# A change to a kernel

A Trainium2 kernel in raw Bass. Each change is traced through the code before it is run; then its result is given, and at the end why.

## The inputs

From the reference program:

~~~python
kernel_name = 'mk_decoder_postln_d1_seqx_r4_4f0264'
~~~

The reference program's inputs, by name, type and shape:

~~~text
x: float32 [1, 2048, 256]
ctx_1024: float32 [1, 1601, 256]
L0_attn_rotation_params: float32 [16, 16]
L0_attn_entangle_params: float32 [16, 16]
L0_xattn_Wq: float32 [256, 256]
L0_xattn_bq: float32 [256]
L0_xattn_Wk: float32 [256, 256]
L0_xattn_bk: float32 [256]
L0_xattn_Wv: float32 [256, 256]
L0_xattn_bv: float32 [256]
L0_xattn_Wo: float32 [256, 256]
L0_xattn_bo: float32 [256]
L0_ffn_weight_q: int8 [256, 256]
L0_ffn_weight_scale: float32 [256]
L0_ffn_bias: float32 [256]
~~~

## The kernel

This version passes the check below. Parts that the changes do not touch are left out, as marked.

~~~python
from contextlib import ExitStack
import math
import numpy as np
import concourse.bass as bass
# ... lines 5 to 10 stand in the diff
ACT = mybir.ActivationFunctionType
AX = mybir.AxisListType
L, D, H, DH = 2048, 256, 16, 16
NT = L // P
# ... lines 15 to 24 stand in the diff
NF = 9
EPS = 1e-5
TOPK = int(2 * math.log(L))
# ... lines 28 to 36 stand in the diff
    a, b = np.arange(P), np.arange(P)
    ang = 2 * np.pi * ((a[:, None, None] * (f1[None, :, None] + 16 * b[None, None, :])) % L) / L
    c, s = np.cos(ang), np.sin(ang)
    t1 = np.stack([c, s, -s], axis=2)
    t2 = np.stack([c.transpose(2, 1, 0), s.transpose(2, 1, 0)], axis=2)
    wt = np.where((f1 == 0) | (f1 == 8), 1.0, 2.0)
    ang16 = 2 * np.pi * ((f1[:, None] * np.arange(16)[None, :]) % 16) / 16
    w16 = np.stack([np.cos(ang16), -np.sin(ang16)], 1) * wt[:, None, None] / (L * D)
    e16 = np.stack([np.cos(ang16), np.sin(ang16)], 1) * wt[:, None, None] / L
    sgn = np.where(a < 64, 1.0, -1.0)
    sel = np.zeros((P, 68))
    for g in range(4):
        sel[32 * g + np.arange(17), 17 * g + np.arange(17)] = 1
    f = np.float32
    return {
        "tab_fwd": t1.astype(f), "tab_inv": t2.astype(f),
        "tab_w16": np.ascontiguousarray(w16.reshape(18, 16)).astype(f),
        "tab_e16": np.ascontiguousarray(e16.transpose(2, 0, 1).reshape(16, 18)).astype(f),
        "tab_sign": np.stack([sgn, -sgn], 1).astype(f),
        "tab_select": np.concatenate([np.eye(P), sel], 1).astype(f),
    }
def decoder_layer(nc, A, out):
    ctx = ExitStack()
    base = (nc.sbuf_base + 31) // 32 * 32
    KB = 1024
    names = [0]
    def sb(off, shape, dt=F32):
        names[0] += 1
# ... lines 65 to 83 stand in the diff
    sum_junk = sb(O_V + 2 * KB, [P, LC], BF16)
    bias_b = sb(O_V, [P, 2 * D])
    bias_row = sb(O_T2 + 8 * KB, [1, 2 * D])
# ... lines 87 to 95 stand in the diff
    kv = sb(O_KV, [P, NT, 2 * D])
    kvy = sb(O_SP, [P, 16, 2 * D])
    tab_fwd = sb(O_T1, [P, NF, 3, P])
    tab_inv = sb(O_T2, [P, NF, 2, P])
    mid = Region(O_FR, O_FR + 16 * KB)
    attn = [sb(O_V + KB * b, [P, NT, DH]) for b in range(RING)]
    bo_b, ws_b, fb_b = mid([P, D]), mid([P, D]), mid([P, D])
    wffn_int8, wffn = mid([P, CT, D], I8), mid([P, CT, D], BF16)
# ... lines 104 to 107 left out
    nbias = mid([P, NT])
    mv, rstd, expo = mid([P, NT, 2]), mid([P, NT]), mid([P, NT])
    stats = mid([P, NT, 2, 6])
# ... lines 111 to 126 stand in the diff
    y1 = sb(O_P, [P, 16, D])
    scr1 = sb(O_Y, [P, 16, D])
    c_row = sb(O_OSB, [1, L])
    junk = sb(O_OSB + 8 * KB, [P, 2, D])
    c2_row, e_row, w_row = (sb(o, [1, L]) for o in (O_Y, O_X, O_X + 8 * KB))
    gtmp = sb(O_OSB, [P, 2, 2, P])
    c_big = sb(O_OSB, [P, 8, D])
    z = sb(O_SP, [P, NF, 2, D])
    zs_a, zs_b = sb(O_SP + 18 * KB, [P, 14, D]), sb(O_X, [P, 16, D])
    x2 = sb(O_Y, [P, NT, D])
    x2b = sb(O_KV, [P, NT, D])
    TILE_OF = [0, 8] + [t for n in range(1, 8) for t in (n, 16 - n)]
    GROUPS = 4
    xq = sb(O_KV + 16 * KB, [P, 4, D])
    xqc = sb(O_KV + 20 * KB, [P, 4, D])
    xqb = sb(O_KV + 24 * KB, [P, NT, D], BF16)
    xqT = sb(O_KV + 32 * KB, [P, NT, D], BF16)
    y3 = sb(O_SP, [P, NT, D])
    x3 = sb(O_X, [P, NT, D])
    ps = ctx.enter_context(nc.psum_tensor("ps", [P, 8, CHUNK], F32))
    mx_ps = [ps[:, 0:2, :], ps[:, 2:4, :]]
    def ex_bank(c, wide):
# ... lines 149 to 157 stand in the diff
            sems[name] = ctx.enter_context(nc.semaphore(name))
        return sems[name]
    HALF = L // 2
    PIECES = [(0, 0, slice(0, HALF)), (1, 0, slice(0, HALF)), (0, 0, slice(HALF, L)), (1, 0, slice(HALF, L)),
              (0, 1, slice(0, L)), (1, 1, slice(0, L))]
    CTX_BANKS = (4, 5, 7)
    kq_loaded = [S(f"kq_loaded{b}") for b in range(RING)]
    m_rows = [S(f"m_rows{b}") for b in range(RING)]
    parts_out = [S(f"parts_out{c}") for c in range(CT)]
# ... lines 167 to 170 left out
    slot = [zs_a[:, n, :] for n in range(14)] + [zs_b[:, n, :] for n in range(16)]
    F1, F2, G1, G3, SA1, SA2, SB1, SB2 = slot[22:30]
    O = {4: c_big[:, 4, :], 1: y1[:, 4, :], 2: y1[:, 5, :], 3: y1[:, 6, :], 5: y1[:, 7, :], 6: y1[:, 8, :], 7: y1[:, 9, :]}
# ... lines 174 to 186 stand in the diff
            sp.dma_start(xT[:, 0, HALF * n:HALF * n + HALF], A["xT"][0:P, HALF * n:HALF * n + HALF])\
              .then_inc(S(f"xT_in{n}"), 16)
        sp.dma_start(weights[:, :, :], A["weights"].rearrange("(g p) n -> p g n", p=P)).then_inc(S("weights_in"), 16)
# ... lines 190 to 225 stand in the diff
        sp.dma_start(wffn_int8[:, :, :], A["wffnT_bytes"].bitcast(I8).rearrange("(c p) n -> p c n", p=P))\
          .then_inc(S("late_in"), 16)
        assert len(late) + 1 == LATE_LOADS
        sp.wait_ge(S("kv_ps"), NCT)
        sp.wait_ge(S("csum_ready"), CT)
# ... lines 231 to 247 stand in the diff
        sp.wait_ge(S("w_ready"), 1)
        sp.dma_start(w_tiles[:, :], w_row[0:1, :].rearrange("p (t i) -> p t i", i=P)).then_inc(S("w_turned"), 16)
        o_v = out.rearrange("(n p) c -> p n c", p=P)
        stores = 0
        for k in range(GROUPS):
            sp.wait_ge(S("x3_ready"), min(4 * k + 4, NT - 2))
            if k == GROUPS - 1:
                sp.wait_ge(S("x3_last"), 2)
            tiles = sorted(TILE_OF[4 * k:4 * k + 4])
            while tiles:
                n = 2 if len(tiles) > 1 and tiles[1] == tiles[0] + 1 else 1
                r = slice(tiles[0], tiles[0] + n)
                sp.dma_start(o_v[:, r, :], x3[:, r, :]).then_inc(S("stored"), 16)
                stores, tiles = stores + 1, tiles[n:]
        sp.wait_ge(S("stored"), 16 * stores)
    @block.tensor
    def _(pe):
        pe.sem_inc(S("quads_done"), 2)
        pe.wait_ge(S("weights_in"), 16)
        pe.wait_ge(S("cols_in"), 16)
        for e in range(CT):
            for half, (wl, wr) in enumerate(((wkT, wqT), (wvT, wo))):
                for c in range(CT):
                    pe.matmul(ps[:, 4 + e, half * D:(half + 1) * D], wl[:, c, e * P:(e + 1) * P], wr[:, c, :],
                              start=(c == 0), stop=(c == CT - 1))
        for half, (bl, wr) in enumerate(((bkc, wqT), (bvc, wo))):
            for c in range(CT):
                pe.matmul(ps[0:1, 7, half * D:(half + 1) * D], bl[:, c:c + 1], wr[:, c, :],
                          start=(c == 0), stop=(c == CT - 1))
        for e in range(CT):
            for c in range(CT):
                pe.matmul(ps[:, 6, e:e + 1], wkT[:, c, e * P:(e + 1) * P], bqc[:, c:c + 1],
                          start=(c == 0), stop=(c == CT - 1))
        for c in range(CT):
            last = pe.matmul(ps[0:1, 6, 4:5], bkc[:, c:c + 1], bqc[:, c:c + 1], start=(c == 0), stop=(c == CT - 1))
        last.then_inc(S("fold_ps"), 1)
        def context(n):
            t, half, c = n // 4, n // 2 % 2, n % 2
# ... lines 286 to 294 left out
            last = pe.matmul(ps[0:m, CTX_BANKS[t % 3], half * D:(half + 1) * D], ctxT[:, c, t * P:t * P + m],
                             ab[:, c, half * D:(half + 1) * D], start=(c == 0), stop=(c == CT - 1))
            if n % 4 == 3:
                last.then_inc(S("kv_ps"), 1)
# ... lines 299 to 311 stand in the diff
                pe.wait_ge(S("probs_ready"), e + 1)
            elif j == 0:
# ... lines 314 to 326 stand in the diff
            last.then_inc(S("quads_done"), 1)
        def turn_out(h, bank):
            pe.wait_ge(S("o_copied"), h + 1)
            for s in range(4):
                last = pe.matmul(out_t[bank][:, s, :, :], o_sb[bank][:, s * P:(s + 1) * P], sel[:, :],
# ... lines 332 to 334 left out
        for use in range(2 * AHEAD):
            g, half = use // 2, use % 2
            if use == 0:
                pe.wait_ge(S("first_loaded"), 16 * 12)
            if g == UNITS and half == 0:
                pe.wait_ge(kq_loaded[1], 16 * LOADS)
            maxima(g // UNITS, half, g % UNITS, use)
            while use >= FIRST and done < 4 * NCT and done * (2 * UNITS + 2 - FIRST) < (use + 1 - FIRST) * 4 * NCT:
                context(done)
                done += 1
            if use == 2 * UNITS + 1:
                pe.wait_ge(S("consts_in"), 32)
                pe.wait_ge(S("fold_sb"), 6)
# ... lines 348 to 363 stand in the diff
                if more:
                    for c in range(4 if wide else 2):
                        scores(it, n + 1, c, wide)
                if j == 0:
                    pe.wait_ge(S("v_ready"), h + 1)
                values(it, n)
                if more and not wide:
                    scores(it, n + 1, 2)
                    scores(it, n + 1, 3)
                if j == 13 and (not last or hb + 1 < count):
# ... lines 374 to 382 stand in the diff
                if j == UNITS - 1:
                    turn_out(h, hb % 2)
# ... lines 385 to 392 stand in the diff
            pe.matmul(re, tab_fwd[:, f, 0, :], yr, start=True, stop=not odd)
            if odd:
                pe.matmul(re, tab_fwd[:, f, 2, :], src[:, SLOT_I[f], cols], start=False, stop=True)
# ... lines 396 to 401 left out
        pe.wait_ge(S("mx_free"), 2 * H * UNITS + 2)
        pe.wait_ge(S("csum_ready"), CT)
        for c in range(CT):
            last = pe.matmul(ps[0:1, 3, 0:1], csum[:, c:c + 1], gvec[:, c:c + 1], start=(c == 0), stop=(c == CT - 1))
        last.then_inc(S("fold_ps"), 1)
        for n, f in enumerate(X_ORDER):
# ... lines 408 to 411 left out
            forward(kvy, slice(0, D), f, ps[:, n % 4, 0:D], ps[:, n % 4, D:2 * D]).then_inc(S("kf_ps"), 1)
        pe.wait_ge(S("probs_ready"), H * 64 + 2)
        pe.wait_ge(S("attn_ready"), H + 1)
        for n, f in enumerate(X_ORDER):
            if f == 0:
                pe.wait_ge(S("y1_first"), 1)
            elif f == 4:
                pe.wait_ge(S("y1_four"), 1)
            elif f == 1:
                pe.wait_ge(S("y1_odd"), 1)
            elif f == 2:
# ... lines 423 to 425 left out
            elif n == 8:
                pe.wait_ge(S("prod_done"), 2)
            b = (4 + n) % 8
            forward(y1, slice(0, D), f, ps[:, b, 0:D], ps[:, b, D:2 * D]).then_inc(S("x1f_ps"), 1)
# ... lines 430 to 434 left out
        pe.transpose(ps[0:18, 1, 0:P], u_sb[:, :], ident[:, :]).then_inc(S("u_ps"), 1)
        pe.wait_ge(S("u_sb"), 2)
        pe.matmul(ps[0:16, 2, 0:P], w16[:, :], uT[:, :], start=True, stop=True).then_inc(S("corr_ps"), 1)
        for n, f in enumerate(F_ORDER):
# ... lines 439 to 441 left out
            forward(kvy, slice(D, 2 * D), f, ps[:, b, 0:D], ps[:, b, D:2 * D]).then_inc(S("vf_ps"), 1)
# ... lines 443 to 451 left out
        for n, f in enumerate(F_ORDER):
# ... lines 453 to 467 left out
        for k in range(GROUPS):
            pe.wait_ge(S("xqb_ready"), k + 1)
            for n in range(4):
                for c in range(CT):
                    o = 128 * n + 64 * c
                    last = pe.transpose(ps[:, k % 2, o:o + 64].bitcast(BF16), xqb[:, 4 * k + n, c * P:(c + 1) * P],
                                        identb[:, :])
# ... lines 475 to 478 left out
            for n in range(4):
                for c in range(CT):
                    last = pe.matmul(ps[:, 4 + 2 * (k % 2) + n // 2, n % 2 * D:(n % 2 + 1) * D],
                                     xqT[:, 4 * k + n, c * P:(c + 1) * P], wffn[:, c, :],
                                     start=(c == 0), stop=(c == CT - 1))
            last.then_inc(S("ffn_ps"), 1)
    @block.scalar
    def _(act):
# ... lines 487 to 504 stand in the diff
            act.activation(ab[:, e, :], ps[:, 4 + e, :], ACT.Copy).then_inc(S("fold_sb"), 1)
        act.activation(gvec[:, :], ps[:, 6, 0:2], ACT.Copy).then_inc(S("fold_sb"), 1)
        act.activation(bb[0:1, :], ps[0:1, 6, 4:5], ACT.Copy).then_inc(S("fold_sb"), 1)
        act.wait_ge(S("fold_ps"), 2)
        act.activation(bias_b[:, :], ps[:, 6, :], ACT.Copy).then_inc(S("fold_sb"), 1)
        act.wait_ge(S("consts_in"), 16)
        act.activation(identb[:, :], ident[:, :], ACT.Copy).then_inc(S("consts_in"), 16)
        def copy_turned(h, bank, sent):
# ... lines 513 to 523 stand in the diff
                    if c:
                        act.wait_ge(S("csum_ready"), c)
                    act.activation(sum_junk[:, :], ctxT[:, c, :], ACT.Copy, accum_out=csum[:, c:c + 1])\
                       .then_inc(S("csum_ready"), 1)
            if t == NCT - 1:
                copy_turned(0, 0, None)
            act.wait_ge(S("kv_ps"), t + 1)
            if t == NCT - 1:
# ... lines 532 to 542 stand in the diff
            act.wait_ge(S("quads_done"), (h + 1) * UNITS + 2)
            act.activation(o_sb[bank][:, :], o_ps[bank], ACT.Copy).then_inc(S("o_copied"), 1)
# ... lines 545 to 551 stand in the diff
                    exps(it, n + 1, 0, wide)
                    exps(it, n + 1, 1, wide)
                if j == UNITS - 1:
                    copy_out(h, hb % 2)
                if more:
# ... lines 557 to 568 stand in the diff
            act.wait_ge(S("kf_ps"), n + 1)
            act.activation(spec[:, f, 0:2, :], ps[:, n % 4, :].rearrange("p (a c) -> p a c", a=2), ACT.Copy)\
# ... lines 571 to 578 left out
        act.activation(uT[:, :], ps[0:18, 1, 0:P], ACT.Copy).then_inc(S("u_sb"), 1)
        act.wait_ge(S("corr_ps"), 1)
        act.activation(c_tiles[:, :], ps[0:16, 2, 0:P], ACT.Copy).then_inc(S("corr_tiles"), 1)
        for n, f in enumerate(F_ORDER):
            act.wait_ge(S("vf_ps"), n + 1)
            b = 3 + n % 4
            act.activation(spec[:, f, 2:4, :], ps[:, b, :].rearrange("p (a c) -> p a c", a=2), ACT.Copy)\
               .then_inc(S("vf_sb"), 1)
            act.activation(spec[:, f, 4, :], ps[:, b, 0:D], ACT.Copy, scale=-1.0).then_inc(S("vf_sb"), 1)
# ... lines 588 to 592 left out
        for n, f in enumerate(F_ORDER):
            if n >= 2:
                act.wait_ge(S("g_ready"), 2 * (n - 1))
            act.activation(gtmp[:, n % 2, :, :], tab_inv[:, f, :, :], ACT.Copy, scale=hf[:, f, 0:1])\
               .then_inc(S("g_tmp"), 1)
        def norm2(k, first, last):
            act.wait_ge(S("nbias2_ready"), k + 1)
            for n in range(4 * k + first, 4 * k + last):
# ... lines 601 to 603 left out
        for k in range(GROUPS):
            g = slice(4 * k, 4 * k + 4)
            act.wait_ge(S("xinv_ready"), k + 1)
            for n in range(4 * k, 4 * k + 4):
                act.activation(xq[:, n % 4, :], x2[:, n, :], ACT.Copy, bias=ROUND, scale=xinv[:, n:n + 1])\
# ... lines 609 to 612 left out
            act.activation(xqb[:, g, :], xqc[:, :, :], ACT.Copy, bias=-ROUND).then_inc(S("xqb_ready"), 1)
# ... lines 614 to 616 left out
            act.activation(xqT[:, g, :], ps[:, k % 2, :].bitcast(BF16).rearrange("p (n c) -> p n c", n=4),
                           ACT.Copy).then_inc(S("xqT_sb"), 1)
        for n in range(NT - 2):
# ... lines 620 to 624 left out
    def _(pool):
        chain = [0]
        def link(ins):
            chain[0] += 1
            ins.then_inc(S("pool_chain"), 1)
            pool.wait_ge(S("pool_chain"), chain[0])
        def tt(o, a, b, op):
            return pool.tensor_tensor(o, a, b, op)
        def scaled(o, a, by):
# ... lines 634 to 660 stand in the diff
                pool.wait_ge(S("quads_done"), (h - RING + 1) * UNITS + 2)
            pool.tensor_copy(v_ring[h % RING][:, :, 0:DH], x_sb[:, :, h * DH:(h + 1) * DH]).then_inc(S("v_ready"), 1)
        def residual(h):
            pool.wait_ge(S("attn_ready"), h + 2)
            tt(y_sb[:, :, h * DH:(h + 1) * DH], attn[h % RING][:, :, :], x_sb[:, :, h * DH:(h + 1) * DH], ALU.add)\
# ... lines 666 to 673 left out
            link(tt(s[:, 8, :], s[:, 5, :], s[:, 7, :], ALU.subtract))
            link(tt(s[:, 9, :], s[:, 5, :], s[:, 7, :], ALU.add))
# ... lines 676 to 682 stand in the diff
            yield
            even_side(x, y, s)
# ... lines 685 to 718 left out
                    link(tt(y[:, o + 3, :], s[:, 10, :], s[:, 8, :], ALU.subtract))
                yield
# ... lines 721 to 729 stand in the diff
            ins = tt(kv[0:n, t, :], kv[0:n, t, :], bias_b[0:n, :], ALU.add)
        link(ins)
        pool.sem_inc(S("attn_used"), RING)
        work = kv_dft()
        for h in range(H):
            next(work, None)
            residual(h)
            if h + RING < H:
                take_values(h + RING)
        for _ in work:
            pass
        pairs = lambda a: a.rearrange("p (s t) -> p s t", s=2)
        def difference(g):
            a, b = slice(2 * g, 2 * g + 2), slice(8 + 2 * g, 10 + 2 * g)
# ... lines 744 to 781 left out
        pool.sem_inc(S("sines_ready"), 1)
        def inverse_roots(k, name):
            g = slice(4 * k, 4 * k + 4)
# ... lines 785 to 789 left out
        def with_bias(k):
            g = slice(4 * k, 4 * k + 4)
            pool.wait_ge(S("x2_ready"), min(4 * k + 4, NT - 2))
# ... lines 793 to 796 left out
        def add_x2(k):
            g = slice(4 * k, 4 * k + 4)
# ... lines 799 to 812 left out
    def _(dve):
        chain = [0]
        def link(ins):
            chain[0] += 1
            ins.then_inc(S("dve_chain"), 1)
# ... lines 818 to 866 stand in the diff
            dve.reciprocal(recip[:, bank, :, :], out_t[bank][:, :, :, 16]).then_inc(S("recip_ready"), 1)
            dve.wait_ge(S("recip_ready"), h + 1)
            dve.wait_ge(S("attn_used"), h + 1)
            dve.tensor_tensor(attn[b][:, :, :].rearrange("p (c s) d -> p s c d", s=4), out_t[bank][:, :, :, 0:DH],
                              recip[:, bank, :, :].unsqueeze(3).broadcast_to([P, 4, 4, DH]), ALU.mult)\
# ... lines 872 to 879 stand in the diff
                reduce_max(half, g, 2 * g + half)
                if g == UNITS and half == 0:
                    split(0, 0, 1, True)
            if g == UNITS - 1:
                split(0, 0, 0, True)
# ... lines 885 to 894 stand in the diff
                    split(h_max, g // UNITS % 2, 0)
                if last and n == (count - 1) * UNITS + 4:
                    dve.wait_ge(S("attn_used"), H - 1 + RING)
                    for t in range(NT):
                        ins = dve.bn_stats(stats[:, t, 0, :], y_sb[:, t, 0:D - DH])
# ... lines 900 to 909 stand in the diff
            link(last)
            for t in tiles:
                last = dve.bn_aggr(mv[:, t, :], stats[:, t, 0, :])
            last.then_inc(S(name), 1)
        def norm(dst, src, t):
            return dve.tensor_scalar(dst[:, t, :], src[:, t, :], mv[:, t, 0:1], rstd[:, t:t + 1],
                                     ALU.subtract, ALU.mult)
        dve.wait_ge(S("attn_used"), H + RING)
        y, s = y1, scr1
        def ln1_moments(g):
            tiles = (2 * g, 2 * g + 1, 2 * g + 8, 2 * g + 9)
            for t in tiles:
                last = dve.bn_stats(stats[:, t, 1, :], y_sb[:, t, D - DH:D])
            link(last)
            for t in tiles:
                last = dve.bn_aggr(mv[:, t, :], stats[:, t, :, :].rearrange("p a b -> p (a b)"))
            last.then_inc(S("var1"), 1)
        def ln1_norm(g):
            dve.wait_ge(S("var1_root"), g + 1)
            dve.wait_ge(S("var1"), g + 1)
            r = slice(8 + 2 * g, 10 + 2 * g)
            dve.scalar_tensor_tensor(nbias[:, r], mv[:, r, 0], -1.0, rstd[:, r], ALU.mult, ALU.mult)\
# ... lines 932 to 934 left out
        def ln1_sums(g):
            dve.wait_ge(S("x1_dve"), g + 1)
            dve.wait_ge(S("x1_act"), 2 * g + 2)
            a, b = slice(2 * g, 2 * g + 2), slice(8 + 2 * g, 10 + 2 * g)
            dve.tensor_tensor(y[:, a, :], x1[:, a, :], x1[:, b, :], ALU.add).then_inc(S("y1_sum"), 1)
        def second_stage(n):
            a, b = slice(2 * n, 2 * n + 2), slice(4 + 2 * n, 6 + 2 * n)
# ... lines 942 to 963 left out
        def stt(o, a, by, b, op):
            return dve.scalar_tensor_tensor(o, a, by, b, ALU.mult, op)
# ... lines 966 to 968 left out
        for side in range(2):
# ... lines 970 to 976 left out
            dve.tensor_scalar(g0, s[:, p + 2, :], cb, None, ALU.mult)
            link(dve.tensor_scalar(g1, s[:, p + 2, :], ca, None, ALU.mult))
# ... lines 979 to 990 left out
        dve.sem_inc(S("y1_odd"), 1)
# ... lines 992 to 999 left out
        for n, f in enumerate(X_ORDER):
# ... lines 1001 to 1003 left out
            for m in range(2):
                if n:
                    dve.wait_ge(S("prod_done"), 2 * n - 1 + m)
                dve.tensor_tensor_reduce(out=junk[:, m, :], in0=ps[:, b, m * D:(m + 1) * D], in1=spec[:, f, m, :],
                                         scale=1.0, scalar=0.0, op0=ALU.mult, op1=ALU.add,
# ... lines 1009 to 1011 left out
        link(dve.scalar_tensor_tensor(extra[:, :], bb[:, :], float(LC), extra[:, :], ALU.mult, ALU.add))
        link(dve.scalar_tensor_tensor(ri[0:1, 0, 0:1], extra[:, :], float(L), ri[0:1, 0, 0:1], ALU.mult, ALU.add))
        dve.wait_ge(S("late_in"), 16 * LATE_LOADS)
        dve.tensor_copy(rj[:, :, 0], ri[:, :, 0]).then_inc(S("rj_ready"), 1)
        dve.tensor_scalar(rj[:, :, 1], ri[:, :, 1], sign[:, 1:2], None, ALU.mult).then_inc(S("rj_ready"), 1)
        dve.tensor_scalar(rj[:, :, 2], ri[:, :, 1], sign[:, 0:1], None, ALU.mult).then_inc(S("rj_ready"), 1)
# ... lines 1018 to 1023 left out
        dve.tensor_tensor(by_cos[:, :, :], up, cos_t, ALU.mult)
        link(dve.tensor_tensor(by_sin[:, :, :], up, sin_t, ALU.mult))
# ... lines 1026 to 1029 left out
        dve.tensor_scalar(nmax[:, :], top[:, 0:1], -1.0, None, ALU.mult).then_inc(S("nmax_ready"), 1)
# ... lines 1031 to 1035 left out
        dve.scalar_tensor_tensor(w_row[:, :], w_row[:, :], NEG, e_row[:, :], ALU.is_equal, ALU.mult,
# ... lines 1037 to 1043 left out
        dve.scalar_tensor_tensor(by_cos[:, :, :], hp, wrec_b[:, 0:1], cos_t, ALU.mult, ALU.mult)
        link(dve.scalar_tensor_tensor(by_sin[:, :, :], hp, wrec_b[:, 0:1], sin_t, ALU.mult, ALU.mult))
# ... lines 1046 to 1052 left out
        dve.tensor_scalar(hf[:, :, 2], hp2[:, :, 1], -1.0, None, ALU.mult).then_inc(S("hf_sb"), 1)
        dve.wait_ge(S("hf_sb"), 2)
        for n, f in enumerate(F_ORDER):
# ... lines 1056 to 1058 left out
        def take(n):
# ... lines 1060 to 1063 left out
            if i is None:
                ins = stt(z[:, f, 0, :], y1[:, r, :], 1.0 / 16, o[:, 0:D], ALU.add)
            else:
                ins = stt(z[:, f, :, :], y1[:, r:i + 1:i - r, :], 1.0 / 8, o.rearrange("p (a c) -> p a c", a=2), ALU.add)
            ins.then_inc(S("z_sb"), 1)
        C = lambda f: z[:, f, 0, :]
        tt = lambda o, a, b, op: dve.tensor_tensor(o, a, b, op)
# ... lines 1071 to 1103 left out
        dve.tensor_scalar(V2, Q2, S1, None, ALU.mult)
        link(dve.tensor_scalar(V3, Q2, C1, None, ALU.mult))
# ... lines 1106 to 1117 left out
        dve.tensor_scalar(W1, SB1, C1, None, ALU.mult)
        dve.tensor_scalar(W2, SB1, S1, None, ALU.mult)
# ... lines 1120 to 1137 left out
        def negated_mean(k, name, done):
            g = slice(4 * k, 4 * k + 4)
# ... lines 1140 to 1156 left out
        for k in range(GROUPS):
# ... lines 1158 to 1163 left out
            dve.wait_ge(S("x2_ready"), min(4 * k + 4, NT - 2))
# ... lines 1165 to 1187 left out
        dve.wait_ge(S("y3_made"), NT)
# ... lines 1189 to 1192 left out
        for n in (NT - 2, NT - 1):
            dve.tensor_scalar(x3[:, TILE_OF[n], :], y3[:, n, :], mv[:, n, 0:1], rstd[:, n:n + 1],
                              ALU.subtract, ALU.mult).then_inc(S("x3_last"), 1)
# ... lines 1196 to 1220 left out
~~~

## The check

Each version is built for the chip and then run in the instruction-level simulator with its race detector on. The run must end, and the outputs must be finite and agree with the reference within bounds. A version can fail by a data race, a semaphore race, a deadlock, NaN or inf, wrong values, a read of memory that it has not written, or a refusal by the build. The simulator fills memory that was never written with NaN and refuses most reads of bytes that still belong to an earlier tile. The race detector takes semaphore waits and drains, with what follows from them, as order. Queue order serves between TensorE's matmuls and transposes, except in the row-tile case below; on another engine it does not order a compute instruction's write after an earlier compute instruction's read, whatever the distance. It also counts as data races, when nothing orders them, two engines on one PSUM bank and 32-partition quadrant, reads included; two matmuls from different row tiles of one tiling mode into one bank and quadrant; and two Pool instructions in which different Q7 cores both read or both write the same 16 partitions, the cores being counted from each operand's start partition. A wait on an engine's compute instruction covers its earlier compute instructions. Most reads of SBUF or PSUM bytes last written under another tensor's name are refused, padding included.

## Change 1, to the kernel above

~~~diff
--- before.py
+++ after.py
@@ -5,6 +5,7 @@
 from concourse import mybir
 P = 128
 F32 = mybir.dt.float32
+F32R = mybir.dt.float32r
 BF16 = mybir.dt.bfloat16
 I8 = mybir.dt.int8
 ALU = mybir.AluOpType
@@ -15,10 +16,12 @@
 LC = 1601
 NCT = (LC + P - 1) // P
 CT = D // P
-ROWS = 6 * DH
-KROWS = ROWS + 3
-RING = 4
-LOOPS = 3
+ROWS = 3 * DH
+KROWS = ROWS + 2
+GROUP = 64
+RING = 3
+BODY = 6
+LOOPS = 2
 UNITS = 16
 AHEAD = 20
 CHUNK = 512
@@ -28,9 +31,9 @@
 NEG = -3.0e38
 ROUND = 1.5 * 2.0 ** 23
 C1, S1, R2 = math.cos(math.pi / 8), math.sin(math.pi / 8), math.sqrt(0.5)
-K_PARTS = [(0, 3, 0), (48, 2, 0), (80, 1, 0)]
-Q_PARTS = [(0, 1, 0), (16, 1, 0), (32, 1, 0), (48, 1, 1), (64, 1, 1), (80, 1, 2)]
-LOADS = len(K_PARTS) + len(Q_PARTS)
+K_PARTS = [(0, 0), (16, 1), (32, 0)]
+Q_PARTS = [(0, 0), (16, 0), (32, 1)]
+LOADS = 2 * (len(K_PARTS) + len(Q_PARTS))
 LATE_LOADS = 7
 def tables():
     f1 = np.arange(NF)
@@ -65,19 +68,21 @@
         return nc.alloc_sbuf_tensor_at(f"t{names[0]}", shape, dt, offset=base + off)
     O_X, O_Y, O_KV, O_KQ = 0, 16 * KB, 32 * KB, 64 * KB
     O_SP, O_P, O_OSB, O_V = 88 * KB, 120 * KB, 136 * KB, 140 * KB
-    O_T1, O_T2, O_FR, O_S = 146 * KB, 160 * KB, 170 * KB, 186 * KB
+    O_T1, O_T2, O_FR, O_S, O_RING = 146 * KB, 160 * KB, 170 * KB, 186 * KB, 191 * KB + 768
     class Region:
         def __init__(self, at, end):
             self.at, self.end = at, end
         def __call__(self, shape, dt=F32):
-            size = int(np.prod(shape[1:])) * {F32: 4, BF16: 2, I8: 1}[dt]
+            size = int(np.prod(shape[1:])) * {F32: 4, F32R: 4, BF16: 2, I8: 1}[dt]
             t = sb(self.at, shape, dt)
             self.at += (size + 31) // 32 * 32
             assert self.at <= self.end, (self.at, self.end)
             return t
     xT = sb(O_Y, [P, CT, L])
-    parts = [sb(O_SP + 8 * KB * n, [P, CT, L], BF16) for n in range(6)]
-    full = [sb(O_FR + 8 * KB * n, [P, L]) for n in range(2)]
+    O_FULL, O_HIGH = (O_SP, O_FR), (O_SP + 16 * KB, O_P)
+    full = [[sb(O_FULL[c] + 8 * KB * n, [P, L]) for n in range(2)] for c in range(CT)]
+    high = [[sb(O_HIGH[c] + 8 * KB * n, [P, L]) for n in range(2)] for c in range(CT)]
+    high_r = [[sb(O_HIGH[c] + 8 * KB * n, [P, L], F32R) for n in range(2)] for c in range(CT)]
     ctxT = sb(O_T1, [P, CT, LC])
     weights = sb(O_T2, [P, 4 * CT, D])
     wkT, wqT, wvT, wo = (weights[:, CT * n:CT * n + CT, :] for n in range(4))
@@ -87,9 +92,8 @@
     ab = sb(O_OSB, [P, CT, 2 * D])
     x_sb = sb(O_X, [P, NT, D])
     y_sb = x_sb
-    o_ring = [O_KQ, O_KQ + 8 * KB, O_KQ + 16 * KB, O_Y]
-    k_ring = [sb(o, [P, L], BF16) for o in o_ring]
-    q_ring = [sb(o + 4 * KB, [P, L], BF16) for o in o_ring]
+    k_ring = [sb(o, [P, L], F32R) for o in (O_KQ, O_KQ + 16 * KB, O_RING)]
+    q_ring = [sb(o, [P, L], F32R) for o in (O_KQ + 8 * KB, O_Y, O_RING + 8 * KB)]
     probs = [sb(O_P + 2 * KB * n, [P, CHUNK]) for n in range(8)]
     o_sb = [sb(O_OSB + 2 * KB * n, [P, CHUNK]) for n in range(2)]
     v_ring = [sb(O_Y + 8 * KB + 2 * KB * b, [P, NT, 32]) for b in range(RING)]
@@ -111,16 +115,18 @@
     amax, xscale, xinv = mid([P, NT]), mid([P, NT]), mid([P, NT])
     top, wsum, wrec, nmax = mid([1, 16]), mid([1, 1]), mid([1, 1]), mid([1, 1])
     wrec_b = mid([P, 1])
-    small = Region(O_S, O_S + 5 * KB + 700)
+    small = Region(O_S, O_RING)
     select, identb = small([P, P + 68]), small([P, P], BF16)
     ident, sel = select[:, 0:P], select[:, P:P + 68]
     cols = small([P, 5 * CT])
     rotc, entc, bqc, bkc, bvc = (cols[:, CT * n:CT * n + CT] for n in range(5))
     ones_row = small([1, P])
-    mx, negm, mrest = small([P, 2, NT, 2]), small([P, NT]), small([P, NT])
-    msplit, mT, recip = small([P, 8, NT], BF16), small([3 * NT, P], BF16), small([P, 2, 4, 4])
+    mx, negm = small([P, 2, NT, 2]), small([P, NT])
+    mT, recip = small([2 * NT, P]), small([P, 2, 4, 4])
+    o_split, msplit = small.at, small([P, 8, NT])
+    msplit_r = sb(o_split, [P, 8, NT], F32R)
     csum, gvec, bb, extra = small([P, CT]), small([P, CT]), small([1, 1]), small([1, 1])
-    assert base + O_S + 5 * KB + 700 <= 212863
+    assert base + O_RING + 16 * KB <= 229344
     x1 = sb(O_X, [P, NT, D])
     spec = sb(O_KV, [P, NF, 5, D])
     gtab = sb(O_KV + 46 * KB, [P, NF, 2, P])
@@ -149,9 +155,9 @@
         return ps[:, c - 2 if wide and c >= 2 else 4 + c % 2, :]
     o_ps = [ps[:, 6 + n, :] for n in range(2)]
     out_t = [ps[:, 6 + n, 0:NT * 17].rearrange("p (s c d) -> p s c d", s=4, d=17) for n in range(2)]
-    mt_ps = [ps[:, 6 + n, 384:448].bitcast(BF16) for n in range(2)]
-    ks = nc.dram_tensor("k_parts", [3, D, L], BF16, kind="Internal").ap()
-    qs = nc.dram_tensor("q_parts", [3, D, L], BF16, kind="Internal").ap()
+    mt_ps = [ps[:, 6 + n, 384:512] for n in range(2)]
+    ks = nc.dram_tensor("k_parts", [2, D, L], F32, kind="Internal").ap()
+    qs = nc.dram_tensor("q_parts", [2, D, L], F32, kind="Internal").ap()
     sems = {}
     def S(name):
         if name not in sems:
@@ -174,13 +180,18 @@
     SD = c_big[:, 5, :]
     block = ctx.enter_context(nc.Block())
     def load(sp, b, h):
-        for r, n, m in K_PARTS:
-            sp.dma_start(k_ring[b][r:r + DH * n, :], ks[m:m + n, bass.ds(h * DH, DH), :]).then_inc(kq_loaded[b], 16)
-        for r, n, m in Q_PARTS:
-            sp.dma_start(q_ring[b][r:r + DH * n, :], qs[m:m + n, bass.ds(h * DH, DH), :]).then_inc(kq_loaded[b], 16)
+        for r in (0, GROUP):
+            for o, m in K_PARTS:
+                sp.dma_start(k_ring[b][r + o:r + o + DH, :].bitcast(F32), ks[m, bass.ds(h * DH, DH), :])\
+                  .then_inc(kq_loaded[b], 16)
+            for o, m in Q_PARTS:
+                sp.dma_start(q_ring[b][r + o:r + o + DH, :].bitcast(F32), qs[m, bass.ds(h * DH, DH), :])\
+                  .then_inc(kq_loaded[b], 16)
     def rows(sp, b, h):
         sp.wait_ge(S("mT_copied"), h + 1)
-        sp.dma_start(q_ring[b][ROWS:KROWS, :].rearrange("p (t i) -> p t i", i=P), mT[:, :]).then_inc(m_rows[b], 16)
+        for r in (0, GROUP):
+            sp.dma_start(q_ring[b][r + ROWS:r + KROWS, :].bitcast(F32).rearrange("p (t i) -> p t i", i=P), mT[:, :])\
+              .then_inc(m_rows[b], 16)
     @block.sync
     def _(sp):
         for n in range(2):
@@ -190,36 +201,35 @@
         sp.dma_start(ctxT[:, :, :], A["ctxT"].rearrange("(c p) t -> p c t", p=P)).then_inc(S("ctx_in"), 16)
         sp.dma_start(xT[:, 1, :], A["xT"][P:2 * P, :]).then_inc(S("xT_in2"), 16)
         x_v = A["x"].rearrange("(n p) c -> p n c", p=P)
-        for m in range(3):
-            if m < 2:
-                sp.wait_ge(S(f"part{m + 1}_ready"), 4)
-            else:
-                sp.wait_ge(S("part3_k"), 2)
-            for r, n, first in K_PARTS:
-                if first <= m < first + n:
-                    sp.dma_start(k_ring[0][r + DH * m:r + DH * m + DH, :], parts[3 + m][0:DH, 0, :])\
-                      .then_inc(S("first_loaded"), 16)
-            if m == 2:
-                sp.wait_ge(S("part3_q"), 2)
-            for r, _, part in Q_PARTS:
-                if part == m:
-                    sp.dma_start(q_ring[0][r:r + DH, :], parts[m][0:DH, 0, :]).then_inc(S("first_loaded"), 16)
+        def send_first(ring, parts, m, tile):
+            for r in (0, GROUP):
+                for o, part in parts:
+                    if part == m:
+                        sp.dma_start(ring[0][r + o:r + o + DH, :].bitcast(F32), tile[0:DH, :]).then_inc(S("first_loaded"), 16)
+        sp.wait_ge(S("high_ready"), 3)
+        send_first(q_ring, Q_PARTS, 0, high[0][0])
+        sp.wait_ge(S("high_ready"), 4)
+        sp.wait_ge(S("k_ones_first"), 2)
+        send_first(k_ring, K_PARTS, 0, high[0][1])
+        sp.wait_ge(S("low_ready"), 3)
+        send_first(q_ring, Q_PARTS, 1, full[0][0])
+        sp.wait_ge(S("low_ready"), 4)
+        send_first(k_ring, K_PARTS, 1, full[0][1])
         def send_parts(c):
-            for n in range(6):
-                dst = ks if n >= 3 else qs
-                sp.dma_start(dst[n % 3, c * P:(c + 1) * P, :], parts[n][:, c, :]).then_inc(parts_out[c], 16)
+            for m, tiles in enumerate((high[c], full[c])):
+                sp.dma_start(qs[m, c * P:(c + 1) * P, :], tiles[0][:, :]).then_inc(parts_out[c], 16)
+                sp.dma_start(ks[m, c * P:(c + 1) * P, :], tiles[1][:, :]).then_inc(parts_out[c], 16)
         send_parts(0)
         for i in range(4):
             sp.dma_start(x_sb[:, 4 * i:4 * i + 4, :], x_v[:, 4 * i:4 * i + 4, :]).then_inc(S("x_in"), 16)
-        sp.wait_ge(parts_out[0], 96)
+        sp.wait_ge(parts_out[0], 64)
+        sp.wait_ge(S("k_ones"), 4)
         load(sp, 1, 1)
         load(sp, 2, 2)
-        sp.wait_ge(S("full_ready"), 6)
-        load(sp, 3, 3)
-        sp.wait_ge(S("part3_late"), 2)
+        sp.wait_ge(S("low_late"), 2)
         send_parts(1)
         rows(sp, 0, 0)
-        sp.wait_ge(parts_out[1], 96)
+        sp.wait_ge(parts_out[1], 64)
         late = [(bo_b, "bo_b"), (ws_b, "ws_b"), (fb_b, "fb_b"), (sign, "tab_sign"), (w16, "tab_w16"), (e16, "tab_e16")]
         for t, name in late:
             sp.dma_start(t[:, :], A[name]).then_inc(S("late_in"), 16)
@@ -231,17 +241,17 @@
         sp.dma_start(tab_fwd[:, :, :, :], A["tab_fwd"]).then_inc(S("tabs_in"), 16)
         sp.dma_start(tab_inv[:, :, :, :], A["tab_inv"]).then_inc(S("tabs_in"), 16)
         def step(it, hb, more_rows, more_loads):
-            h = it * RING + hb
+            h = it * BODY + hb
             if more_rows:
                 rows(sp, (hb + 1) % RING, h + 1)
             if more_loads:
                 sp.wait_ge(S("quads_done"), (h + 1) * UNITS + 2)
                 load(sp, hb % RING, h + RING)
         with sp.Fori(0, LOOPS) as it:
-            for hb in range(RING):
+            for hb in range(BODY):
                 step(it, hb, True, True)
-        for hb in range(H - LOOPS * RING):
-            h = LOOPS * RING + hb
+        for hb in range(H - LOOPS * BODY):
+            h = LOOPS * BODY + hb
             step(LOOPS, hb, h + 1 < H, h + RING < H)
         sp.wait_ge(S("corr_tiles"), 1)
         sp.dma_start(c_row[0:1, :].rearrange("p (t i) -> p t i", i=P), c_tiles[:, :]).then_inc(S("corr_sb"), 16)
@@ -299,13 +309,13 @@
         def maxima(b, half, tile, use):
             pe.wait_ge(S("mx_free"), use + 1)
             for n in range(2):
-                k0 = half * 1024 + n * CHUNK
-                last = pe.matmul(mx_ps[half][:, n, :], q_ring[b][0:ROWS, tile * P:(tile + 1) * P],
-                                 k_ring[b][0:ROWS, k0:k0 + CHUNK], start=True, stop=True)
+                k0, r = half * 1024 + n * CHUNK, slice(n * GROUP, n * GROUP + ROWS)
+                last = pe.matmul(mx_ps[half][:, n, :], q_ring[b][r, tile * P:(tile + 1) * P],
+                                 k_ring[b][r, k0:k0 + CHUNK], start=True, stop=True)
             last.then_inc(S("mx_ready"), 1)
         def turn_maxima(h, bank):
             pe.wait_ge(S("split_ready"), h + 1)
-            pe.transpose(mt_ps[bank], msplit[:, :, :].rearrange("p m t -> p (m t)"), identb[:, :])\
+            pe.transpose(mt_ps[bank], msplit[:, :, :].rearrange("p m t -> p (m t)"), ident[:, :])\
               .then_inc(S("mT_ready"), 1)
         def exponents(b, c, j, e, wide):
             if not wide or (j == 0 and c < 2):
@@ -314,13 +324,14 @@
                 pe.wait_ge(S("mx_free"), 2 * H * UNITS + 2)
             else:
                 pe.wait_ge(S("probs_ready"), e - 1)
-            pe.matmul(ex_bank(c, wide), k_ring[b][0:KROWS, j * P:(j + 1) * P],
-                      q_ring[b][0:KROWS, c * CHUNK:(c + 1) * CHUNK], start=True, stop=True).then_inc(S("scores_ready"), 1)
+            r = slice(c % 2 * GROUP, c % 2 * GROUP + KROWS)
+            pe.matmul(ex_bank(c, wide), k_ring[b][r, j * P:(j + 1) * P],
+                      q_ring[b][r, c * CHUNK:(c + 1) * CHUNK], start=True, stop=True).then_inc(S("scores_ready"), 1)
         def values(it, n):
             hb, j = n // UNITS, n % UNITS
             if j == 0:
-                pe.wait_ge(S("mT_copied"), it * RING + hb + 1)
-            pe.wait_ge(S("probs_ready"), (it * (RING * UNITS) + n) * 4 + 6)
+                pe.wait_ge(S("mT_copied"), it * BODY + hb + 1)
+            pe.wait_ge(S("probs_ready"), (it * (BODY * UNITS) + n) * 4 + 6)
             for c in range(4):
                 last = pe.matmul(o_ps[hb % 2][32 * c:32 * c + 32, :], v_ring[hb % RING][:, j, :],
                                  probs[4 * (n % 2) + c][:, :], start=(j == 0), stop=(j == UNITS - 1))
@@ -348,16 +359,16 @@
                 turn_maxima(0, 0)
         pe.wait_ge(S("kv_sb"), NCT)
         pe.wait_ge(S("v_set"), RING)
-        pe.wait_ge(S("k_ones"), RING)
+        pe.wait_ge(S("k_ones"), 4)
         def scores(it, n, c, wide=False):
             hb, j = n // UNITS, n % UNITS
             if j == 0 and c == 0:
-                pe.wait_ge(m_rows[hb % RING], (it + hb // RING) * 16 + 16)
-            exponents(hb % RING, c, j, it * (RING * UNITS * 4) + 4 * n + c, wide)
+                pe.wait_ge(m_rows[hb % RING], (it * (BODY // RING) + hb // RING) * 32 + 32)
+            exponents(hb % RING, c, j, it * (BODY * UNITS * 4) + 4 * n + c, wide)
         def heads(it, count, last):
             for n in range(count * UNITS):
                 hb, j = n // UNITS, n % UNITS
-                h = it * RING + hb
+                h = it * BODY + hb
                 g = n + AHEAD
                 more = not last or n + 1 < count * UNITS
                 wide = last and n + 1 >= (count - 1) * UNITS
@@ -374,9 +385,9 @@
                     pe.wait_ge(S("attn_ready"), h + 1)
                     turn_maxima(h + 1, (hb + 1) % 2)
                 if not last or g < count * UNITS:
-                    mb, tile, use = g // UNITS % RING, g % UNITS, (it * (RING * UNITS) + g) * 2
+                    mb, tile, use = g // UNITS % RING, g % UNITS, (it * (BODY * UNITS) + g) * 2
                     if tile == 0:
-                        nth = it + g // UNITS // RING + (1 if mb else 0)
+                        nth = it * (BODY // RING) + g // UNITS // RING + (1 if mb else 0)
                         pe.wait_ge(kq_loaded[mb], nth * (16 * LOADS))
                     maxima(mb, 0, tile, use)
                     maxima(mb, 1, tile, use + 1)
@@ -385,8 +396,8 @@
         for c in range(4):
             scores(0, 0, c)
         with pe.Fori(0, LOOPS) as it:
-            heads(it, RING, False)
-        heads(LOOPS, H - LOOPS * RING, True)
+            heads(it, BODY, False)
+        heads(LOOPS, H - LOOPS * BODY, True)
         def forward(src, cols, f, re, im):
             yr = src[:, SLOT_R[f], cols]
             odd = f not in (0, 8)
@@ -487,18 +498,12 @@
         act.sem_inc(S("probs_ready"), 2)
         act.dma_start(cols[:, :], A["cols"]).then_inc(S("cols_in"), 16)
         act.dma_start(select[:, :], A["tab_select"]).then_inc(S("consts_in"), 16)
-        def part(m, n):
+        def take_high(n):
             kq, c, r = PIECES[n]
-            if m == 0:
-                act.wait_ge(S("full_ready"), n + 1)
-            elif n < 4:
-                act.wait_ge(S("rest_ready"), n + 1)
-            else:
-                act.wait_ge(S("rest_late"), n - 3)
-            act.activation(parts[3 * kq + m][:, c, r], full[kq][:, r], ACT.Copy).then_inc(S(f"part{m + 1}_ready"), 1)
-        for m in range(2):
-            for n in range(4):
-                part(m, n)
+            act.wait_ge(S("full_ready"), n + 1)
+            act.activation(high_r[c][kq][:, r], full[c][kq][:, r], ACT.Copy).then_inc(S("high_ready"), 1)
+        for n in range(4):
+            take_high(n)
         act.wait_ge(S("fold_ps"), 1)
         act.activation(bias_row[0:1, :], ps[0:1, 7, :], ACT.Copy).then_inc(S("fold_sb"), 1)
         for e in range(CT):
@@ -513,11 +518,11 @@
             act.wait_ge(S("mT_ready"), h + 1)
             if sent:
                 act.wait_ge(*sent)
-            act.activation(mT[:, :], mt_ps[bank][0:3 * NT, :], ACT.Copy).then_inc(S("mT_copied"), 1)
+            act.activation(mT[:, :], mt_ps[bank][0:2 * NT, :], ACT.Copy).then_inc(S("mT_copied"), 1)
         for t in range(NCT):
-            if t in (3, 5):
-                part((t - 3) // 2, 4)
-                part((t - 3) // 2, 5)
+            if t == 3:
+                take_high(4)
+                take_high(5)
             if t == 9:
                 act.wait_ge(S("ctx_in"), 16)
                 for c in range(CT):
@@ -532,11 +537,11 @@
                 act.wait_ge(S("kv_zero"), 1)
             n = min(P, LC - t * P)
             act.activation(kv[0:n, t, :], ps[0:n, CTX_BANKS[t % 3], :], ACT.Copy).then_inc(S("kv_sb"), 1)
-        act.wait_ge(parts_out[1], 96)
+        act.wait_ge(parts_out[1], 64)
         def exps(it, n, r, wide=False):
-            e = it * (RING * UNITS * 4) + 4 * n + r
+            e = it * (BODY * UNITS * 4) + 4 * n + r
             if r == 0:
-                act.wait_ge(S("quads_done"), it * (RING * UNITS) + n + 1)
+                act.wait_ge(S("quads_done"), it * (BODY * UNITS) + n + 1)
             act.wait_ge(S("scores_ready"), e + 1)
             act.activation(probs[4 * (n % 2) + r][:, :], ex_bank(r, wide), ACT.Exp).then_inc(S("probs_ready"), 1)
         def copy_out(h, bank):
@@ -545,7 +550,7 @@
         def heads(it, count, last):
             for n in range(count * UNITS):
                 hb, j = n // UNITS, n % UNITS
-                h = it * RING + hb
+                h = it * BODY + hb
                 more = not last or n + 1 < count * UNITS
                 wide = last and n + 1 >= (count - 1) * UNITS
                 if more:
@@ -557,12 +562,12 @@
                     exps(it, n + 1, 2, wide)
                     exps(it, n + 1, 3, wide)
                 if j == 13 and (not last or hb + 1 < count):
-                    copy_turned(h + 1, (hb + 1) % 2, (m_rows[hb % RING], (it + hb // RING) * 16 + 16))
+                    copy_turned(h + 1, (hb + 1) % 2, (m_rows[hb % RING], (it * (BODY // RING) + hb // RING) * 32 + 32))
         for r in range(4):
             exps(0, 0, r)
         with act.Fori(0, LOOPS) as it:
-            heads(it, RING, False)
-        heads(LOOPS, H - LOOPS * RING, True)
+            heads(it, BODY, False)
+        heads(LOOPS, H - LOOPS * BODY, True)
         act.wait_ge(S("fold_ps"), 3)
         act.activation(extra[0:1, :], ps[0:1, 3, 0:1], ACT.Copy).then_inc(S("fold_sb"), 1)
         for n, f in enumerate(X_ORDER):
@@ -634,27 +639,17 @@
             return pool.tensor_scalar(o, a, by, None, ALU.mult)
         pool.memset(ones_row[:, :], 1.0).then_inc(S("ones_set"), 1)
         pool.memset(kv[:, NCT - 1:NT, :], 0.0).then_inc(S("kv_zero"), 1)
-        for n in (0, 2):
-            r = PIECES[n][2]
-            pool.wait_ge(S("part2_ready"), n + 1)
-            tt(parts[2][:, 0, r], full[0][:, r], parts[1][:, 0, r], ALU.subtract).then_inc(S("part3_q"), 1)
-        pool.wait_ge(S("part3_q"), 2)
-        link(pool.memset(k_ring[2][ROWS:KROWS, :], 1.0))
-        pool.sem_inc(S("k_ones"), 1)
+        for b in (1, 2):
+            for r in (GROUP // 2, GROUP + GROUP // 2):
+                pool.memset(k_ring[b][r:r + GROUP // 2, :], 1.0).then_inc(S("k_ones"), 1)
         pool.wait_ge(S("full_ready"), 6)
         for b in range(RING):
             pool.memset(v_ring[b][:, :, 16:17], 1.0)
             pool.memset(v_ring[b][:, :, 17:32], 0.0).then_inc(S("v_set"), 1)
         for n in (4, 5):
             kq, c, r = PIECES[n]
-            pool.wait_ge(S("part1_ready"), n + 1)
-            tt(full[kq][:, r], full[kq][:, r], parts[3 * kq][:, c, r], ALU.subtract).then_inc(S("rest_late"), 1)
-        for n in (4, 5):
-            kq, c, r = PIECES[n]
-            pool.wait_ge(S("rest_late"), n - 3)
-            pool.wait_ge(S("part2_ready"), n + 1)
-            tt(parts[3 * kq + 2][:, c, r], full[kq][:, r], parts[3 * kq + 1][:, c, r], ALU.subtract)\
-                .then_inc(S("part3_late"), 1)
+            pool.wait_ge(S("high_ready"), n + 1)
+            tt(full[c][kq][:, r], full[c][kq][:, r], high[c][kq][:, r], ALU.subtract).then_inc(S("low_late"), 1)
         pool.wait_ge(S("x_in"), 64)
         def take_values(h):
             if h >= RING:
@@ -676,7 +671,7 @@
         def kv_dft():
             x, y, s = kv, kvy, kv
             for c in range(CT):
-                pool.wait_ge(parts_out[c], 96)
+                pool.wait_ge(parts_out[c], 64)
             link(tt(y[:, 0:8, :], x[:, 0:8, :], x[:, 8:16, :], ALU.add))
             yield
             link(tt(y[:, 8:16, :], x[:, 0:8, :], x[:, 8:16, :], ALU.subtract))
@@ -721,9 +716,6 @@
             pool.memset(expo[:, :], -0.5).then_inc(S("kvy_ready"), 1)
         for h in range(RING):
             take_values(h)
-        pool.wait_ge(S("v_ready"), RING)
-        link(pool.memset(k_ring[3][ROWS:KROWS, :], 1.0))
-        pool.sem_inc(S("k_ones"), 1)
         pool.wait_ge(S("kv_sb"), NCT)
         for t in range(NCT):
             n = min(P, LC - t * P)
@@ -818,49 +810,42 @@
             dve.wait_ge(S("dve_chain"), chain[0])
         dve.sem_inc(S("mx_free"), 2)
         dve.sem_inc(S("attn_ready"), 1)
-        dve.memset(msplit[:, 3:8, :], 0.0)
-        for b in range(2):
-            dve.memset(k_ring[b][ROWS:KROWS, :], 1.0).then_inc(S("k_ones"), 1)
+        dve.memset(msplit[:, 2:8, :], 0.0)
+        for r in (GROUP // 2, GROUP + GROUP // 2):
+            dve.memset(k_ring[0][r:r + GROUP // 2, :], 1.0).then_inc(S("k_ones_first"), 1)
         dve.wait_ge(S("cols_in"), 16)
         def full_piece(n):
             kq, c, r = PIECES[n]
             if kq:
-                ins = dve.tensor_scalar(full[1][:, r], xT[:, c, r], entc[:, c:c + 1], None, ALU.mult)
+                ins = dve.tensor_scalar(full[c][1][:, r], xT[:, c, r], entc[:, c:c + 1], None, ALU.mult)
             else:
                 dve.wait_ge(S(f"xT_in{n // 2}"), 16)
-                ins = dve.tensor_scalar(full[0][:, r], xT[:, c, r], rotc[:, c:c + 1], float(DH) ** -0.5, ALU.mult, ALU.mult)
+                ins = dve.tensor_scalar(full[c][0][:, r], xT[:, c, r], rotc[:, c:c + 1], float(DH) ** -0.5, ALU.mult, ALU.mult)
             ins.then_inc(S("full_ready"), 1)
         for n in range(4):
             full_piece(n)
         for n in range(4):
-            kq, _, r = PIECES[n]
-            dve.wait_ge(S("part1_ready"), n + 1)
+            kq, c, r = PIECES[n]
+            dve.wait_ge(S("high_ready"), n + 1)
             dve.wait_ge(S("full_ready"), n + 1)
-            dve.tensor_tensor(full[kq][:, r], full[kq][:, r], parts[3 * kq][:, 0, r], ALU.subtract)\
-               .then_inc(S("rest_ready"), 1)
-        for n in (1, 3):
-            r = PIECES[n][2]
-            dve.wait_ge(S("part2_ready"), n + 1)
-            dve.wait_ge(S("rest_ready"), n + 1)
-            dve.tensor_tensor(parts[5][:, 0, r], full[1][:, r], parts[4][:, 0, r], ALU.subtract).then_inc(S("part3_k"), 1)
+            dve.tensor_tensor(full[c][kq][:, r], full[c][kq][:, r], high[c][kq][:, r], ALU.subtract)\
+               .then_inc(S("low_ready"), 1)
         def reduce_max(half, g, use):
             dve.wait_ge(S("mx_ready"), use + 1)
             dve.tensor_reduce(mx[:, g // UNITS % 2, g % UNITS, half:half + 1], mx_ps[half], AX.XY, ALU.max).then_inc(S("mx_free"), 1)
         def split(h, parity, step, first=False):
             def then(ins, n):
                 ins.then_inc(S("split_chain"), 1)
-                dve.wait_ge(S("split_chain"), h * 4 + n)
+                dve.wait_ge(S("split_chain"), h * 2 + n)
             if step == 0:
                 dve.wait_ge(S("mx_free"), (h + 1) * (2 * UNITS) + 2)
                 then(dve.tensor_reduce(negm[:, :], mx[:, parity, :, :], AX.X, ALU.max, negate=True), 1)
                 if not first:
                     dve.wait_ge(S("mT_ready"), h)
-                then(dve.tensor_copy(msplit[:, 0, :], negm[:, :]), 2)
-                dve.tensor_tensor(mrest[:, :], negm[:, :], msplit[:, 0, :], ALU.subtract).then_inc(S("split_chain"), 1)
+                dve.tensor_copy(msplit_r[:, 0, :], negm[:, :]).then_inc(S("split_chain"), 1)
             else:
-                dve.wait_ge(S("split_chain"), h * 4 + 3)
-                then(dve.tensor_copy(msplit[:, 1, :], mrest[:, :]), 4)
-                dve.tensor_tensor(msplit[:, 2, :], mrest[:, :], msplit[:, 1, :], ALU.subtract)\
+                dve.wait_ge(S("split_chain"), h * 2 + 2)
+                dve.tensor_tensor(msplit[:, 1, :], negm[:, :], msplit[:, 0, :], ALU.subtract)\
                    .then_inc(S("split_ready"), 1)
         def normalise(b, h, bank):
             dve.wait_ge(S("outt_ready"), h + 1)
@@ -872,8 +857,6 @@
                .then_inc(S("attn_ready"), 1)
         for g in range(AHEAD):
             if g == 3:
-                dve.wait_ge(S("part3_k"), 2)
-                dve.wait_ge(S("part3_q"), 2)
                 full_piece(4)
                 full_piece(5)
             for half in range(2):
@@ -885,10 +868,10 @@
         def heads(it, count, last):
             for n in range(count * UNITS):
                 g = n + AHEAD
-                h_max = it * RING + g // UNITS
+                h_max = it * BODY + g // UNITS
                 for half in range(2):
                     if not last or g < count * UNITS:
-                        reduce_max(half, g, (it * (RING * UNITS) + g) * 2 + half)
+                        reduce_max(half, g, (it * (BODY * UNITS) + g) * 2 + half)
                     if half == 0 and g % UNITS == 0 and (not last or g <= count * UNITS):
                         split(h_max - 1, None, 1)
                 if g % UNITS == UNITS - 1 and (not last or g < count * UNITS):
@@ -900,10 +883,10 @@
                     link(ins)
                 if n % UNITS == UNITS - 1:
                     hb = n // UNITS
-                    normalise(hb % RING, it * RING + hb, hb % 2)
+                    normalise(hb % RING, it * BODY + hb, hb % 2)
         with dve.Fori(0, LOOPS) as it:
-            heads(it, RING, False)
-        heads(LOOPS, H - LOOPS * RING, True)
+            heads(it, BODY, False)
+        heads(LOOPS, H - LOOPS * BODY, True)
         def moments(src, tiles, name):
             for t in tiles:
                 last = dve.bn_stats(stats[:, t, 0, :], src[:, t, :])
~~~

### Trace

1. The diff, hunk by hunk.
   - F32R is added. ROWS=48, KROWS=50, GROUP=64, RING=3, BODY=6, LOOPS=2; new K_PARTS and Q_PARTS; LOADS=12.
   - O_RING is new. `parts` gives way to `full`, `high` and `high_r`, with two names on one address for high.
   - `k_ring` and `q_ring` become F32R at new offsets.
   - `mT` is 32 rows of F32; `msplit` is F32 with a second name `msplit_r`; `mrest` goes.
   - `mt_ps` is bank 6 or 7, columns 384:512. `ks` and `qs` are F32, [2, D, L].
   - Sync engine: `load`, `rows`, `send_first`, `send_parts`, the waits on parts_out (64) and k_ones (4), the loop step.
   - TensorE: maxima, exponents and scores use two row groups, with new counts.
   - ScalarE: `take_high`, `copy_turned` of 32 rows, counts.
   - Pool: memsets of the ones rows, two late subtractions.
   - VectorE: ones of ring 0, `full_piece`, the low subtractions, `split` with two chain steps.

2. Space. O_RING = 191*1024+768 = 196352, plus 16384 gives 212736. The assert needs base <= 229344-212736 = 16608. The old assert needed base <= 212863-196284 = 16579, and it passed, so the new one holds. The top is at most 16576+212736 = 229312, below 224 KiB = 229376. For the small region, O_S = 190464 and its end 196352 give 5888 bytes. In 32-byte steps: select 784 → 800, identb 256, cols 40 → 64, ones_row 512, mx 256, negm 64, mT 512, recip 128, msplit 512, then csum, gvec, bb, extra 4*32=128: 3232. It fits.

3. Score arithmetic. The k rows are high, low, high and the q rows are high, high, low, giving hh + lh + hl, with 48 and 49 as ones against the two rows of the split maximum. The transpose of `msplit` puts m0's 16 tiles then m1's 16 on partitions 0..31, and `rows` walks 2 rows of 16 by 128. The order agrees.

4. Row tiles. Could two row groups meet in one bank? Maxima n=0 (rows 0:48) goes to banks 0 and 2, n=1 (rows 64:112) to 1 and 3. Exponents c%2 picks both the group and bank 4 or 5; wide c=2,3 go to banks 0 and 1, with groups 0 and 64. Every bank keeps one row group. Closed by `slice(c % 2 * GROUP, ...)` beside `ex_bank`.

5. Load counts. first_loaded: q part 0 gives 4, k part 0 gives 4, q part 1 gives 2, k part 1 gives 2: 12, matching `16 * 12`. A `load` gives 12 increments of 16 = LOADS. For ring 1, its first use g=16 needs nth=1; ring 0 at g=48, it=0 needs 1; at it=1 g=48 needs 2+1=3, after loads of heads 3, 6, 9. m_rows: head 3 is it=0, hb=3: (0+1)*32+32 = 64, two trips of two DMAs. Head 12 (it=2, hb=0): 4*32+32=160, five trips. Consistent.

6. Ones rows. The memsets cover 32..63 and 96..127, so they clobber rows 32..47 of each group. Is a load ahead of them? `sp.wait_ge(S("k_ones_first"), 2)` precedes the ring 0 k load, and `sp.wait_ge(S("k_ones"), 4)` precedes loads 1 and 2. Later loads rewrite only rows 0..47 of a group. Nothing is lost.

7. Reused places. q_ring[1] lies on xT half 0; load 1 waits parts_out[0] >= 64, which follows low_ready 4 and so all four xT reads. high[1] lies at O_P under probs: ScalarE waits `parts_out[1], 64` before exps. full[1] lies under the mid region: late loads wait the same. kvy covers full[0] and high[0]: kv_dft waits both. These close.

8. Split chain. Per head: negm is 1, the msplit_r copy is 2; step 1 waits h*2+2. split_ready follows the subtract, and step 0 of the next head waits `mT_ready` h before rewriting msplit. The negm rewrite follows its own wait on mx_free, whose count includes later VectorE reductions. Ordered.

9. Attn ring. attn_used starts at 3, and head h waits h+1, so residual h-3 is done before attn[h%3] is rewritten. Head 12 starts the tail, with H-12 = 4 heads. In order.

10. Names. Who writes `high`? Allocation: `high = [[sb(O_HIGH[c] + 8 * KB * n, [P, L]) ...` and `high_r = [[sb(O_HIGH[c] + 8 * KB * n, [P, L], F32R) ...`. Each `sb` call increments `names[0]` and calls `nc.alloc_sbuf_tensor_at(f"t{names[0]}", ...)`, so these are distinct tensors on the same bytes. The only printed writer is ScalarE: `act.activation(high_r[c][kq][:, r], full[c][kq][:, r], ACT.Copy)`. For n=0 this writes high_r[0][0][:, 0:1024], with high_ready going to 1.

11. The readers use the other name. VectorE, n=0, waits high_ready 1 and reads `high[c][kq][:, r]` = high[0][0][:, 0:1024]. The sync engine waits for 3 and reads `high[0][0]` in `send_first`; `send_parts` and Pool read `high[c]` too. Does any line write bytes under the name `high`? None does; it appears only as a source. Is it a bitcast view, as `k_ring[...].bitcast(F32)` is? No: that form keeps one tensor, this one allocates two. The check refuses most reads of bytes last written under another tensor's name, these reads of `high` among them, and ordering by high_ready does not alter the name.

12. The same pattern in `msplit`. `dve.tensor_copy(msplit_r[:, 0, :], negm[:, :])` writes under msplit_r. Then `dve.tensor_tensor(msplit[:, 1, :], negm[:, :], msplit[:, 0, :], ...)` reads block 0 under msplit, as does the transpose. The memset covers only `msplit[:, 2:8, :]`, so block 0 is never written under its read name.

13. Operands. DMAs touch F32R rings through bitcast F32, so both sides share a dtype on the HWDGE queue; the Trainium skill's DMA page says a float32r destination otherwise casts, which only SWDGE does. The transpose has F32 input and F32 identity, and its 128 columns 384:512 stay in the bank, clear of out_t's 272. No printed line shows a build refusal.

14. Forecast. The counts, row groups and reuse hold. The two aliased names are met on every schedule, first when VectorE or the sync engine reads `high` after ScalarE wrote `high_r`, at the start of the run. The expected failure is a refused read of bytes that belong to another tensor. The remaining doubt is a builder rule on float32r producers, which the printed lines do not show.

Verdict before the run: it reads memory that it has not written, or goes out of bounds (chance of passing: 14 in 100).

### Result

The version was refused by the build.

~~~text
AssertionError: memset: ap has dtype dt.float32r, which MEMSET cannot write (the compiler back end fails NEFF generation with NCC_IXCG864, an ISA check); memset a float32 bitcast of the access pattern instead, ap.bitcast(dt.float32), which fills it with the constant's float32 bits (a float32r matmul truncates the low 12 mantissa bits of whatever the tile holds)
  line 1201, in kernel: decoder_layer(nc, handles, result)
  line 629, in decoder_layer: @block.gpsimd
  line 644, in _: pool.memset(k_ring[b][r:r + GROUP // 2, :], 1.0).then_inc(S("k_ones"), 1)
~~~

## Why change 1 failed

Another version passed the same check. Against the failing version:

~~~diff
--- before.py
+++ after.py
@@ -81,8 +81,8 @@
     xT = sb(O_Y, [P, CT, L])
     O_FULL, O_HIGH = (O_SP, O_FR), (O_SP + 16 * KB, O_P)
     full = [[sb(O_FULL[c] + 8 * KB * n, [P, L]) for n in range(2)] for c in range(CT)]
-    high = [[sb(O_HIGH[c] + 8 * KB * n, [P, L]) for n in range(2)] for c in range(CT)]
     high_r = [[sb(O_HIGH[c] + 8 * KB * n, [P, L], F32R) for n in range(2)] for c in range(CT)]
+    high = [[t[:, :].bitcast(F32) for t in ts] for ts in high_r]
     ctxT = sb(O_T1, [P, CT, LC])
     weights = sb(O_T2, [P, 4 * CT, D])
     wkT, wqT, wvT, wo = (weights[:, CT * n:CT * n + CT, :] for n in range(4))
@@ -123,8 +123,8 @@
     ones_row = small([1, P])
     mx, negm = small([P, 2, NT, 2]), small([P, NT])
     mT, recip = small([2 * NT, P]), small([P, 2, 4, 4])
-    o_split, msplit = small.at, small([P, 8, NT])
-    msplit_r = sb(o_split, [P, 8, NT], F32R)
+    msplit = small([P, 8, NT])
+    msplit_high = msplit[:, 0, :].bitcast(F32R)
     csum, gvec, bb, extra = small([P, CT]), small([P, CT]), small([1, 1]), small([1, 1])
     assert base + O_RING + 16 * KB <= 229344
     x1 = sb(O_X, [P, NT, D])
@@ -209,7 +209,7 @@
         sp.wait_ge(S("high_ready"), 3)
         send_first(q_ring, Q_PARTS, 0, high[0][0])
         sp.wait_ge(S("high_ready"), 4)
-        sp.wait_ge(S("k_ones_first"), 2)
+        sp.wait_ge(S("k_ones_first"), 1)
         send_first(k_ring, K_PARTS, 0, high[0][1])
         sp.wait_ge(S("low_ready"), 3)
         send_first(q_ring, Q_PARTS, 1, full[0][0])
@@ -223,7 +223,7 @@
         for i in range(4):
             sp.dma_start(x_sb[:, 4 * i:4 * i + 4, :], x_v[:, 4 * i:4 * i + 4, :]).then_inc(S("x_in"), 16)
         sp.wait_ge(parts_out[0], 64)
-        sp.wait_ge(S("k_ones"), 4)
+        sp.wait_ge(S("k_ones"), 2)
         load(sp, 1, 1)
         load(sp, 2, 2)
         sp.wait_ge(S("low_late"), 2)
@@ -359,7 +359,7 @@
                 turn_maxima(0, 0)
         pe.wait_ge(S("kv_sb"), NCT)
         pe.wait_ge(S("v_set"), RING)
-        pe.wait_ge(S("k_ones"), 4)
+        pe.wait_ge(S("k_ones"), 2)
         def scores(it, n, c, wide=False):
             hb, j = n // UNITS, n % UNITS
             if j == 0 and c == 0:
@@ -640,8 +640,7 @@
         pool.memset(ones_row[:, :], 1.0).then_inc(S("ones_set"), 1)
         pool.memset(kv[:, NCT - 1:NT, :], 0.0).then_inc(S("kv_zero"), 1)
         for b in (1, 2):
-            for r in (GROUP // 2, GROUP + GROUP // 2):
-                pool.memset(k_ring[b][r:r + GROUP // 2, :], 1.0).then_inc(S("k_ones"), 1)
+            pool.memset(k_ring[b][:, :].bitcast(F32), 1.0).then_inc(S("k_ones"), 1)
         pool.wait_ge(S("full_ready"), 6)
         for b in range(RING):
             pool.memset(v_ring[b][:, :, 16:17], 1.0)
@@ -811,8 +810,7 @@
         dve.sem_inc(S("mx_free"), 2)
         dve.sem_inc(S("attn_ready"), 1)
         dve.memset(msplit[:, 2:8, :], 0.0)
-        for r in (GROUP // 2, GROUP + GROUP // 2):
-            dve.memset(k_ring[0][r:r + GROUP // 2, :], 1.0).then_inc(S("k_ones_first"), 1)
+        dve.memset(k_ring[0][:, :].bitcast(F32), 1.0).then_inc(S("k_ones_first"), 1)
         dve.wait_ge(S("cols_in"), 16)
         def full_piece(n):
             kq, c, r = PIECES[n]
@@ -842,7 +840,7 @@
                 then(dve.tensor_reduce(negm[:, :], mx[:, parity, :, :], AX.X, ALU.max, negate=True), 1)
                 if not first:
                     dve.wait_ge(S("mT_ready"), h)
-                dve.tensor_copy(msplit_r[:, 0, :], negm[:, :]).then_inc(S("split_chain"), 1)
+                dve.tensor_copy(msplit_high, negm[:, :]).then_inc(S("split_chain"), 1)
             else:
                 dve.wait_ge(S("split_chain"), h * 2 + 2)
                 dve.tensor_tensor(msplit[:, 1, :], negm[:, :], msplit[:, 0, :], ALU.subtract)\
~~~

The change redeclares the rings as `k_ring = [sb(o, [P, L], F32R) ...]`, where they were BF16 before. Pool then runs `pool.memset(k_ring[b][r:r + GROUP // 2, :], 1.0)` for b=1, r=32, so a memset receives an output of dtype float32r. The message states the deciding rule: MEMSET cannot write float32r, and a float32 bitcast must be memset instead. The build stops at that line while tracing the Pool block, so no instruction is simulated.

The VectorE line `dve.memset(k_ring[0][r:r + GROUP // 2, :], 1.0)` has the same fault and was not reached.

The repair's `pool.memset(k_ring[b][:, :].bitcast(F32), 1.0)` and `dve.memset(k_ring[0][:, :].bitcast(F32), 1.0)` cure it: the operand is float32, and the bits of 1.0 have a zero low mantissa, so the truncation named in the message does not alter them. One memset now fills a whole ring, so `k_ones` is awaited at 2 and `k_ones_first` at 1 in place of 4 and 2. The loads still follow those waits, so the data rows are overwritten afterwards.

The old kernel's ring memsets had a BF16 output, which kept them clear of this rule.

On a chip. The build refuses this version, so no program exists and nothing reaches a chip.

The trace in hindsight. Step 13 went wrong. It closed operands with "No printed line shows a build refusal" after looking only at the DMAs and the transpose. Step 6 had the memsets in hand but checked only their rows and order, not their dtype. The code showed the clue: `load`, `rows` and `send_first` all write the rings through `.bitcast(F32)`, while the memsets write the F32R tensors bare. The rule itself stands in the message.

Steps 10 to 12 named a second fault, two tensors on the same bytes (`high`/`high_r`, `msplit`/`msplit_r`). Under the check's stated rule on names it would be refused, but it was not run, as the build stopped first. The passing version lacks it: `high` becomes a bitcast of `high_r`, and `msplit_high` a bitcast of `msplit`.

Step 14 made that second fault the forecast, which was false: the build refused the memset before any read was simulated. Its remaining doubt, a builder rule on float32r producers, pointed at the real cause.

To carry over. When a change turns a buffer into float32r, list every instruction that writes it, memsets included, and check that each may write that dtype; writes that bitcast to float32 beside writes that do not are the place to look.
